# A change to a kernel

A Trainium2 kernel in raw Bass. Each change is traced through the code before it is run; then its result is given, and at the end why.

## The kernel

This version passes the check below. Parts that the changes do not touch are left out, as marked.

~~~python
import concourse.bass as bass
from concourse import mybir
from contextlib import ExitStack
def gnn_gin_then_relational_kernel(
    nc: bass.Bass,
    x: bass.AP,
    src: bass.AP,
    dst: bass.AP,
    edge_type: bass.AP,
    w1: bass.AP,
    b1: bass.AP,
    w2: bass.AP,
# ... lines 13 to 23 left out
):
# ... lines 25 to 30 left out
    ds = bass.ds
    P = 128
    N, D = x.shape
    E = src.shape[0]
    R = w_rel.shape[0]
    EPS = 1e-5
    BLOCKS = -(-N // P)
    NPAD = BLOCKS * P
    TAIL = N - (BLOCKS - 1) * P
    CHUNKS = -(-E // P)
    GROUP = 4
    RING = 32
    HALF = RING // 2
    GROUPS = RING // GROUP
    ITERS = -(-(CHUNKS + BLOCKS - 1) // RING)
    SLOTS = ITERS * RING
    SCOLS = -(-SLOTS // P)
    SLAST = SLOTS - (SCOLS - 1) * P
    BUCKETS = BLOCKS + 1
    PAD_DST = BLOCKS * P
    ECOLS = CHUNKS
# ... lines 52 to 55 left out
    BANK = 512
    NBANKS = -(-NPAD // BANK)
    CW = [(c * BANK, min(BANK, N - c * BANK)) for c in range(NBANKS)]
    TPB = BANK // P
    RO = R * D
    YW = 416
    YPAIRS = RO // (2 * YW)
    BPAIRS = 4
# ... lines 64 to 68 left out
    slot_types = nc.dram_tensor("slot_types", (SLOTS, P), bf16, kind="Internal").ap()
    table = nc.dram_tensor("table", (N, RO), f32, kind="Internal").ap()
    table_rows = table.rearrange("n (r o) -> (n r) o", o=D)
# ... lines 72 to 74 left out
    with ctx:
        def sb(name, shape, dt):
            return ctx.enter_context(nc.sbuf_tensor(name, shape, dt))
        def sem(name):
            return ctx.enter_context(nc.semaphore(name))
        iota_i = sb("iota_i", [P, P], i32)
        part_i = sb("part_i", [P, SCOLS], i32)
        iota_row = sb("iota_row", [P, P], f32)
        slot_no = sb("slot_no", [P, SCOLS], f32)
# ... lines 84 to 89 stand in the diff
        wroot_sb = sb("wroot_sb", [P, D], f32)
        wres_sb = sb("wres_sb", [P, D], f32)
        wrel_sb = sb("wrel_sb", [P, R, D], f32)
        vec = sb("vec", [P, 8], f32)
        V_B1, V_B2, V_G0, V_E0, V_BIAS, V_BRES, V_G1, V_E1 = range(8)
        bias_sum = sb("bias_sum", [P, 1], f32)
        eps_sb = sb("eps_sb", [P, 1], f32)
        counts = sb("counts", [P, BUCKETS + 1], f32)
        tot = sb("tot", [P, BUCKETS + 1], f32)
        zeros = sb("zeros", [P, BUCKETS], f32)
        ends = sb("ends", [P, BUCKETS], f32)
        starts = sb("starts", [P, BUCKETS], f32)
        ends_i = sb("ends_i", [P, BUCKETS], i32)
        starts_i = sb("starts_i", [P, BUCKETS], i32)
# ... lines 104 to 113 left out
        block_base = sb("block_base", [P, SCOLS], f32)
        block_col = sb("block_col", [P, SCOLS], f32)
# ... lines 116 to 118 left out
        type_rows = sb("type_rows", [P, SCOLS, P], bf16)
        src_t = sb("src_t", [P, SLOTS], i32)
        key_t = sb("key_t", [P, SLOTS], i32)
        dloc_t = sb("dloc_t", [P, SLOTS + GROUP], f32)
        type_t = sb("type_t", [P, SLOTS + GROUP], f32)
        xT = sb("xT", [P, NPAD], f32)
        x1T = sb("x1T", [P, NPAD], f32)
        rel_count = sb("rel_count", [R, NPAD], f32)
        idx_now = sb("idx_now", [P, RING], i32)
# ... lines 128 to 134 left out
        flat = stage[:, :, :].rearrange("p a b -> p (a b)")
        hT = flat[:, 0:NPAD]
        gT = flat[:, NPAD:2 * NPAD]
        sqT = flat[:, 2 * NPAD:3 * NPAD]
        x_in = flat[:, 3 * NPAD:4 * NPAD].rearrange("p (t f) -> p t f", f=P)
        y_out = x_in
        base = 4 * NPAD
        slot_rows = flat[:, base:base + SCOLS * 3 * P].bitcast(i32).rearrange("p (j k e) -> p j k e", j=SCOLS, k=3)
        base += SCOLS * 3 * P
        slot_vals = flat[:, base:base + 4 * SCOLS * P].rearrange("p (k j e) -> p k j e", k=4, j=SCOLS)
        K_SRC, K_DLOC, K_TYPE, K_KEY = range(4)
        def prep(n):
            a = 2 * NPAD + n * ECOLS
            return flat[:, a:a + ECOLS]
        edge_data = flat[:, 2 * NPAD:2 * NPAD + 3 * ECOLS].bitcast(i32).rearrange("p (k e) -> p k e", k=3)
        dst_i = edge_data[:, 1, :]
        dst_next = prep(3).bitcast(i32)
# ... lines 152 to 158 stand in the diff
        pos_i = flat[:, 3 * ECOLS:4 * ECOLS].bitcast(i32)
        hi_i = flat[:, 4 * ECOLS:5 * ECOLS].bitcast(i32)
        hi_f = flat[:, 5 * ECOLS:6 * ECOLS]
        addr_i = flat[:, 6 * ECOLS:9 * ECOLS].bitcast(i32).rearrange("p (k e) -> p k e", k=3)
        bucket_off = sb("bucket_off", [P, BUCKETS], f32)
        scat_idx = sb("scat_idx", [P, 3], i32)
# ... lines 165 to 170 stand in the diff
        bn_ms = sb("bn_ms", [P, 1], f32)
        bn_shift = sb("bn_shift", [P, 1], f32)
        ps = ctx.enter_context(nc.psum_tensor("ps", [P, 8 * BANK], f32))
        acc = ps[:, 0:NBANKS * BANK]
# ... lines 175 to 180 stand in the diff
        s_const = sem("s_const")
        s_dst0 = sem("s_dst0")
        s_dst = sem("s_dst")
        s_pad = sem("s_pad")
        s_edges = sem("s_edges")
        s_x = sem("s_x")
        s_w = sem("s_w")
        s_wrel = sem("s_wrel")
        s_cnt = sem("s_cnt")
        s_tot = sem("s_tot")
        s_flag = sem("s_flag")
        s_chunk = sem("s_chunk")
# ... lines 193 to 199 stand in the diff
        s_valt = sem("s_valt")
        s_tables = sem("s_tables")
        s_xtp = sem("s_xtp")
        s_xt = sem("s_xt")
# ... lines 204 to 208 left out
        s_idx = sem("s_idx")
        s_row = [sem(f"s_row{j}") for j in range(RING)]
        s_slot = sem("s_slot")
        s_onehot = sem("s_onehot")
        s_cmm = sem("s_cmm")
        s_cadd = sem("s_cadd")
# ... lines 215 to 217 left out
        s_m2 = sem("s_m2")
        s_h2 = sem("s_h2")
        s_var = sem("s_var")
        s_sd = sem("s_sd")
# ... lines 222 to 230 stand in the diff
        s_tile = sem("s_tile")
        s_ymm = sem("s_ymm")
        s_ya = sem("s_ya")
        s_yd = sem("s_yd")
        s_st = [[sem(f"s_st{a}{b}") for b in range(2)] for a in range(2)]
        s_tbc = [sem(f"s_tbc{h}") for h in range(2)]
        s_toh = sem("s_toh")
        s_oh = sem("s_oh")
        s_inv = sem("s_inv")
# ... lines 240 to 247 stand in the diff
        PE, DVE = mybir.EngineType.PE, mybir.EngineType.DVE
        def slot_columns(nc, engine, s0):
            return nc.values_load_multi_w_load_instructions(
                offs[0:1, ds(s0, GROUP)], engines=[engine], min_val=0, max_val=NPAD - P,
                skip_runtime_bounds_check_because="offs holds min(block, BLOCKS - 1) * P")[1]
        block = ctx.enter_context(nc.Block())
        @block.sync
        def _(sp):
            for a in range(2):
                for b in range(2):
                    sp.sem_inc(s_st[a][b], 16)
            sp.wait_ge(s_dst0, 1)
            sp.dma_start(dst_i[0:EP, :], dst[0:EFULL].rearrange("(p e) -> p e", e=ECOLS)).then_inc(s_dst, 16)
            sp.dma_start(dst_i[EP:EP + 1, 0:EREST], dst[EFULL:E].rearrange("(p e) -> p e", p=1)).then_inc(s_dst, 16)
            sp.dma_start(dst_next[0:EP, :], dst[1:EFULL + 1].rearrange("(p e) -> p e", e=ECOLS)).then_inc(s_dst, 16)
# ... lines 263 to 269 left out
            sp.wait_ge(s_pad, 2)
            sp.dma_start(edges3[CHUNKS - 1:CHUNKS, :, CREST:P], pad_edges[:, :, :]).then_inc(s_edges, 16)
            sp.dma_start(x_in[:, 0:BLOCKS - 1, :],
                         x[0:(BLOCKS - 1) * P, :].rearrange("(t p) f -> p t f", p=P)).then_inc(s_x, 16)
            sp.dma_start(x_in[0:TAIL, BLOCKS - 1, :], x[(BLOCKS - 1) * P:N, :]).then_inc(s_x, 16)
            sp.wait_ge(s_trows, SCOLS)
            sp.dma_start(slot_types[0:(SCOLS - 1) * P, :].rearrange("(j p) e -> p j e", p=P),
                         type_rows[:, 0:SCOLS - 1, :]).then_inc(s_tdram, 16)
            sp.dma_start(slot_types[(SCOLS - 1) * P:SLOTS, :],
                         type_rows[0:SLAST, SCOLS - 1, :]).then_inc(s_tdram, 16)
            def store_tile(t, row, tt, n):
                for hf in range(2):
                    sp.wait_ge(s_ya, t * HPAIR + (3 if hf == 0 else 5) + 2)
                    sp.nop(nofuse=True)
                    sp.wait_ge(s_yd, t * HPAIR + (2 if hf == 0 else 5) + 2)
# ... lines 285 to 287 left out
            with sp.Fori(0, YLOOPS) as it:
                for tt in range(2):
                    store_tile(it * 2 + tt, it * 2 * P + tt * P, tt, P)
            store_tile(BLOCKS - 1, (BLOCKS - 1) * P, 0, TAIL)
            types_flat = slot_types.rearrange("s e -> (s e)")
            def load_types(it, h):
                sp.dma_start(type_bc[:, h, :],
                             types_flat[ds(it * (RING * P) + h * (HALF * P), HALF * P)].partition_broadcast(R)
                             ).then_inc(s_tbc[h], 16)
            sp.wait_ge(s_tdram, 32)
            for h in range(2):
                load_types(0, h)
            with sp.Fori(1, ITERS) as it:
                for h in range(2):
                    sp.wait_ge(s_toh, it * GROUPS + (h + 1) * (GROUPS // 2) - GROUPS)
# ... lines 303 to 309 stand in the diff
                else:
                    sp.dma_start(out[n0:N, :], y_out[0:w, c * TPB, :]).then_inc(s_out, 16)
            sp.wait_ge(s_out, 16 * NBANKS)
            for a in range(2):
                for b in range(2):
                    stores = YLOOPS + (1 if a == 0 else 0)
                    sp.wait_ge(s_st[a][b], 16 + 16 * stores)
        @block.gpsimd
        def _(pool):
            nc.gpsimd.iota(iota_i[:, :], [[1, P]], base=0, channel_multiplier=0)
            nc.gpsimd.iota(part_i[:, :], [[P, SCOLS]], base=0, channel_multiplier=1).then_inc(s_iota, 1)
# ... lines 321 to 326 left out
            with pool.If(unordered > 0):
# ... lines 328 to 330 left out
                for k, arr in ((0, src), (2, edge_type)):
                    pool.dma_start(edge_data[0:EP, k, :],
                                   arr[0:EFULL].rearrange("(p e) -> p e", e=ECOLS)).then_inc(s_sdata, 16)
# ... lines 334 to 337 left out
                with pool.Fori(0, ECOLS) as q:
                    nc.gpsimd.tensor_copy(scat_idx[:, :], addr_i[:, :, ds(q, 1)].rearrange("p k e -> p (k e)"))
                    nc.gpsimd.tensor_copy(scat_val[:, :],
                                          edge_data[:, :, ds(q, 1)].rearrange("p k e -> p (k e)")).then_inc(s_scopy, 1)
# ... lines 342 to 347 left out
                    pool.wait_ge(s_scat, q * 48 + 48)
                    pool.nop(nofuse=True)
            pool.wait_ge(s_chunk, 1)
            for j in range(SCOLS):
# ... lines 352 to 379 stand in the diff
                act.dma_start(tile[:, :], wsrc[:, :]).then_inc(s_w, 16)
            act.dma_start(wrel_sb[:, :, :], w_rel.rearrange("r i o -> i r o")).then_inc(s_wrel, 16)
            for c in range(NBANKS):
# ... lines 383 to 390 stand in the diff
            for c, (n0, w) in enumerate(CW):
                act.wait_ge(s_m1, c + 1)
                nc.scalar.activation(gT[:, n0:n0 + w], bank(c, w), ACT.Relu,
                                     bias=vec[:, V_B1:V_B1 + 1]).then_inc(s_h1, 1)
            for c, (n0, w) in enumerate(CW):
# ... lines 396 to 416 stand in the diff
                for q in range(0, YPAIRS, 2):
                    act.wait_ge(s_ymm, t * YPAIRS + q + 1)
                    if q in (0, 6):
                        act.wait_ge(s_st[tt][q // HPAIR], it * 16 + 16)
                    nc.scalar.copy(stage[0:n, tt, q * 2 * YW:(q + 1) * 2 * YW].rearrange("p (b c) -> p b c", b=2),
                                   bank_pair((tt * YPAIRS + q) % BPAIRS)[0:n]).then_inc(s_ya, 1)
                    if q == 0 and more:
                        nc.scalar.copy(x1_tile[:, 1 - tt, :], x1T[:, ds((t + 1) * P, P)]).then_inc(s_tile, 1)
            with act.Fori(0, YLOOPS) as it:
# ... lines 426 to 444 stand in the diff
            def link(ins):
# ... lines 446 to 456 stand in the diff
            dve.wait_ge(s_iota, 1)
# ... lines 458 to 474 stand in the diff
            link(nc.vector.tensor_tensor_scan(ends[:, :], zeros[:, :], tot[:, 0:BUCKETS], 0.0, ALU.add, ALU.add))
            link(nc.vector.tensor_tensor(starts[:, :], ends[:, :], tot[:, 0:BUCKETS], ALU.subtract))
            link(nc.vector.tensor_tensor(bucket_off[:, :], starts[:, :], aux[:, P:P + BUCKETS], ALU.add))
            link(nc.vector.tensor_scalar(ends_i[:, :], ends[:, :], float(P - 1), None, ALU.add))
            link(nc.vector.tensor_copy(starts_i[:, :], starts[:, :]))
            link(nc.vector.tensor_scalar(ends_i[:, :], ends_i[:, :], P.bit_length() - 1, None, ALU.arith_shift_right))
            link(nc.vector.tensor_scalar(starts_i[:, :], starts_i[:, :], P.bit_length() - 1, None,
                                         ALU.arith_shift_right))
            link(nc.vector.tensor_tensor(span[:, :], ends_i[:, :], starts_i[:, :], ALU.subtract))
            link(nc.vector.memset(nslots[:, :], 0.0))
            link(nc.vector.scalar_tensor_tensor(nslots[:, 0:BLOCKS], tot[:, 0:BLOCKS], 0.0, span[:, 0:BLOCKS],
                                                ALU.is_gt, ALU.mult))
            link(nc.vector.tensor_tensor_scan(slot_end[:, :], zeros[:, :], nslots[:, :], 0.0, ALU.add, ALU.add))
            link(nc.vector.tensor_tensor(shift[:, :], nslots[:, :], slot_end[:, :], ALU.subtract))
            link(nc.vector.tensor_tensor(shift[:, :], shift[:, :], starts_i[:, :], ALU.add))
            for j in range(SCOLS):
                last = nc.vector.tensor_scalar(cmp[:, j, :], slot_end[:, :], slot_no[:, j:j + 1], 0.0,
                                               ALU.is_le, ALU.add, accum_out=slot_block[:, j:j + 1])
            link(last)
            for j in range(SCOLS):
                last = nc.vector.scalar_tensor_tensor(pick[:, j, :], iota_row[:, 0:BUCKETS], slot_block[:, j:j + 1],
                                                      shift[:, :], ALU.is_equal, ALU.mult,
                                                      accum_out=slot_shift[:, j:j + 1])
# ... lines 498 to 502 left out
            nc.vector.tensor_scalar(block_col[:, :], slot_block[:, :], float(BLOCKS - 1), float(P),
                                    ALU.min, ALU.mult).then_inc(s_bcol, 1)
            unordered = dve.value_load(flag[0:1, 0:1], min_val=0, max_val=E)
            with dve.If(unordered > 0):
                nc.vector.memset(zrow, 0.0)
                nc.vector.memset(pos, 0.0).then_inc(s_dsort, 1)
                with dve.Fori(0, BUCKETS) as b:
                    dve.wait_ge(s_dsort, b * 4 + 1)
                    nc.vector.tensor_scalar(mask, block_f, iota_row[:, ds(b, 1)], None,
                                            ALU.is_equal).then_inc(s_dsort, 1)
                    dve.wait_ge(s_dsort, b * 4 + 2)
                    nc.vector.tensor_tensor_scan(rank, zrow, mask, 0.0, ALU.add, ALU.add).then_inc(s_dsort, 1)
                    dve.wait_ge(s_dsort, b * 4 + 3)
                    nc.vector.scalar_tensor_tensor(rank, rank, bucket_off[:, ds(b, 1)], mask,
                                                   ALU.add, ALU.mult).then_inc(s_dsort, 1)
                    dve.wait_ge(s_dsort, b * 4 + 4)
                    nc.vector.tensor_tensor(pos, pos, rank, ALU.add).then_inc(s_dsort, 1)
                done = BUCKETS * 4 + 1
                dve.wait_ge(s_dsort, done)
                nc.vector.tensor_scalar(pos, pos, -1.0, None, ALU.add).then_inc(s_dsort, 1)
# ... lines 523 to 530 left out
                nc.vector.scalar_tensor_tensor(pos, hi_f, float(2 * P), pos, ALU.mult,
                                               ALU.add).then_inc(s_dsort, 1)
                dve.wait_ge(s_dsort, done + 5)
                for k in range(3):
                    last = nc.vector.tensor_scalar(addr_i[:, k, :], pos, float(k * P), None, ALU.add)
# ... lines 536 to 557 stand in the diff
                    onehot[:, par], iota_row[:, :].unsqueeze(1).to_broadcast([P, GROUP, P]),
                    dloc_t[:, ds(s0, GROUP)].unsqueeze(2).to_broadcast([P, GROUP, P]), ALU.is_equal)
            def slot_onehots(s0, par):
                node_onehot(s0, par)
                nc.vector.tensor_tensor(
                    onetype[:, par], iota_row[:, 0:R].unsqueeze(1).to_broadcast([P, GROUP, R]),
                    type_t[:, ds(s0, GROUP)].unsqueeze(2).to_broadcast([P, GROUP, R]),
                    ALU.is_equal).then_inc(s_onehot, 1)
            slot_onehots(0, 0)
            with dve.Fori(0, ITERS) as it:
                for g in range(GROUPS):
                    grp = it * GROUPS + g
                    s0 = it * RING + g * GROUP
                    cols = slot_columns(nc, DVE, s0)
                    dve.wait_ge(s_slot, grp * GROUP + RING)
                    slot_onehots(s0 + GROUP, 1 - g % 2)
                    dve.wait_ge(s_cmm, grp + 1)
                    for j in range(GROUP):
                        dve.wait_ge(s_cadd, grp * GROUP + j + 1)
# ... lines 577 to 613 stand in the diff
                        dve.wait_ge(s_st[tt][q // HPAIR], it * 16 + 16)
# ... lines 615 to 626 stand in the diff
                    par = g % 2
                    h, gh = divmod(g, GROUPS // 2)
                    if gh == 0:
                        dve.wait_ge(s_tbc[h], it * 16 + 16)
                    nc.vector.tensor_scalar(type_oh[:, par, :], type_bc[:, h, gh * GROUP * P:(gh + 1) * GROUP * P],
                                            slot_no[0:R, 0:1], None, ALU.is_equal).then_inc(s_toh, 1)
                    dve.wait_ge(s_slot, grp * GROUP + RING - GROUP + SLOTS)
                    node_onehot(it * RING + g * GROUP, par).then_inc(s_oh, 1)
                    dve.wait_ge(s_oh, grp + 1)
                    dve.wait_ge(s_wmm, grp + 1)
# ... lines 637 to 676 stand in the diff
                    par = g % 2
                    s0 = it * RING + g * GROUP
                    cols = slot_columns(nc, PE, s0)
                    pe.wait_ge(s_onehot, grp + 1)
                    pe.wait_ge(s_cadd, grp * GROUP + 1)
                    for j in range(GROUP):
                        last = nc.tensor.matmul(aux[0:R, j * P:(j + 1) * P], onetype[:, par, j, :],
                                                onehot[:, par, j, :], start=True, stop=True, skip_group_check=True)
                    last.then_inc(s_cmm, 1)
                    for j in range(GROUP):
                        pe.wait_ge(s_row[g * GROUP + j], it * 16 + 16)
                        nc.tensor.matmul(acc[:, ds(cols[j], P)], rows[:, g * GROUP + j, :], onehot[:, par, j, :],
                                         start=False, stop=False, skip_group_check=True).then_inc(s_slot, 1)
            pe.wait_ge(s_w, 16 * 12)
            for c, (n0, w) in enumerate(CW):
                pe.wait_ge(s_h, c + 1)
                nc.tensor.matmul(bank(c, w), w1_sb[:, :], hT[:, n0:n0 + w], start=True, stop=True).then_inc(s_m1, 1)
# ... lines 694 to 709 stand in the diff
                pe.wait_ge(s_tile, t + 1)
                for q in range(YPAIRS):
                    pe.wait_ge(s_ya if q % 2 == 0 else s_yd, t * HPAIR + q // 2 + 1)
                    dest = bank_pair((tt * YPAIRS + q) % BPAIRS)
                    for b in range(2):
                        col = (2 * q + b) * YW
                        last = nc.tensor.matmul(dest[0:n, b, :], x1_tile[:, tt, 0:n], wrel_flat[:, col:col + YW],
                                                start=True, stop=True)
                    last.then_inc(s_ymm, 1)
            with pe.Fori(0, YLOOPS) as it:
                for tt in range(2):
                    table_tile(it * 2 + tt, tt, P)
            table_tile(BLOCKS - 1, 0, TAIL)
            pe.wait_ge(s_ya, 2 + BLOCKS * HPAIR)
            pe.wait_ge(s_yd, 2 + BLOCKS * HPAIR)
# ... lines 725 to 730 left out
            def edge_weights(cols, par):
                for j in range(GROUP):
                    last = nc.tensor.matmul(aux[:, j * P:(j + 1) * P], type_oh[:, par, j * P:(j + 1) * P],
                                            rel_count[:, ds(cols[j], P)], start=True, stop=True,
                                            skip_group_check=True)
                last.then_inc(s_wmm, 1)
            pe.wait_ge(s_toh, 1)
            pe.wait_ge(s_wgt, 1)
            edge_weights(slot_columns(nc, PE, 0), 0)
            with pe.Fori(0, ITERS) as it:
                for g in range(GROUPS):
                    grp = it * GROUPS + g
                    par = g % 2
                    s0 = it * RING + g * GROUP
                    cols = slot_columns(nc, PE, s0)
                    pe.wait_ge(s_wgt, grp + 2)
                    pe.wait_ge(s_toh, grp + 2)
                    edge_weights(slot_columns(nc, PE, s0 + GROUP), 1 - par)
                    for j in range(GROUP):
# ... lines 750 to 762 stand in the diff
        'L1_gnn_gamma', 'L1_gnn_beta']
_OUTS = [((3125, 128), 'float32')]
def kernel(**inputs):
# ... lines 766 to 775 left out
    for i, (shape, dtype) in enumerate(_OUTS):
# ... lines 777 to 782 left out
~~~

## The check

Each version is built for the chip and then run in the instruction-level simulator with its race detector on. The run must end, and the outputs must be finite and agree with the reference within bounds. A version can fail by a data race, a semaphore race, a deadlock, NaN or inf, wrong values, a read of memory that it has not written, or a refusal by the build. The simulator fills memory that was never written with NaN and refuses most reads of bytes that still belong to an earlier tile.

## Change 1, to the kernel above

~~~diff
--- before.py
+++ after.py
@@ -84,6 +84,7 @@
         ident = sb("ident", [P, P], f32)
         before = sb("before", [P, P], f32)
         ones = sb("ones", [P, P], f32)
+        center = sb("center", [P, P], f32)
         avg = sb("avg", [P, P], f32)
         w1_sb = sb("w1_sb", [P, D], f32)
         w2_sb = sb("w2_sb", [P, D], f32)
@@ -152,7 +153,7 @@
         block_i = prep(4).bitcast(i32)
         block_f = prep(5)
         mask = prep(6)
-        lane = prep(7)
+        lanes = flat[:, 0:2 * NPAD].bitcast(bf16)[:, 0:BUCKETS * ECOLS].rearrange("p (b e) -> p b e", b=BUCKETS)
         rank = flat[:, 0:ECOLS]
         pos = flat[:, ECOLS:2 * ECOLS]
         zrow = flat[:, 2 * ECOLS:3 * ECOLS]
@@ -165,6 +166,12 @@
         scat_val = sb("scat_val", [P, 3], i32)
         bn6 = sb("bn6", [P, NBANKS, 6], f32)
         bn2 = sb("bn2", [P, 2], f32)
+        ln_sd = sb("ln_sd", [P, BLOCKS], f32)
+        ln_rs = sb("ln_rs", [P, BLOCKS], f32)
+        ln_nb = sb("ln_nb", [P, BLOCKS], f32)
+        ln6 = sb("ln6", [P, BLOCKS, 6], f32)
+        ln2 = sb("ln2", [P, BLOCKS, 2], f32)
+        shift_c = sb("shift_c", [P, 1], f32)
         bn_sd = sb("bn_sd", [P, 1], f32)
         bn_rs = sb("bn_rs", [P, 1], f32)
         bn_scale = sb("bn_scale", [P, 1], f32)
@@ -175,6 +182,10 @@
         aux = ps[:, 7 * BANK:8 * BANK]
         def bank(c, w=BANK):
             return ps[:, c * BANK:c * BANK + w]
+        def node_tiles(c):
+            return c * TPB, -(-CW[c][1] // P), min(P, CW[c][1])
+        def node_var(c):
+            return bank(c, node_tiles(c)[1])
         def bank_pair(n):
             return ps[:, 2 * BANK * n:2 * BANK * (n + 1)].rearrange("p (b c) -> p b c", b=2)[:, :, 0:YW]
         s_iota = sem("s_iota")
@@ -193,7 +204,7 @@
         s_bcol = sem("s_bcol")
         s_offp = sem("s_offp")
         s_off = sem("s_off")
-        s_srows = sem("s_srows")
+        s_srows = [sem(f"s_srows{j}") for j in range(SCOLS)]
         s_vals = sem("s_vals")
         s_trows = sem("s_trows")
         s_tdram = sem("s_tdram")
@@ -222,9 +233,15 @@
         s_scale = sem("s_scale")
         s_bn = sem("s_bn")
         s_u = sem("s_u")
-        s_mean = sem("s_mean")
+        s_eps = sem("s_eps")
+        s_ct = sem("s_ct")
+        s_ctc = sem("s_ctc")
+        s_cc = sem("s_cc")
+        s_lrs = sem("s_lrs")
+        s_lbc = sem("s_lbc")
+        s_lvar = sem("s_lvar")
+        s_o = sem("s_o")
         s_cent = sem("s_cent")
-        s_sq = sem("s_sq")
         s_msq = sem("s_msq")
         s_lsd = sem("s_lsd")
         s_ln = sem("s_ln")
@@ -240,8 +257,6 @@
         s_wmm = sem("s_wmm")
         s_wgt = sem("s_wgt")
         s_zt = sem("s_zt")
-        s_oa = sem("s_oa")
-        s_od = sem("s_od")
         s_out = sem("s_out")
         s_dve = sem("s_dve")
         s_dsort = sem("s_dsort")
@@ -303,7 +318,7 @@
                     sp.nop(nofuse=True)
                     load_types(it, h)
             for c, (n0, w) in enumerate(CW):
-                sp.wait_ge(s_oa if c % 2 == 0 else s_od, c // 2 + 1)
+                sp.wait_ge(s_o, c + 1)
                 if w == BANK:
                     sp.dma_start(out[n0:n0 + w, :].rearrange("(t p) f -> p t f", p=P),
                                  y_out[:, c * TPB:(c + 1) * TPB, :]).then_inc(s_out, 16)
@@ -352,28 +367,26 @@
                 n = P if j < SCOLS - 1 else SLAST
                 pool.indirect_dma_start(slot_rows[0:n, j, :, :].rearrange("p k e -> p (k e)"), None, edges[:, :],
                                         bass.IndirectOffsetOnAxis(ap=slot_chunk_i[0:n, j:j + 1], axis=0)
-                                        ).then_inc(s_srows, 16)
-            def gather_layer(layer, source, index):
+                                        ).then_inc(s_srows[j], 16)
+            def gather_layer(layer, source):
                 with pool.Fori(0, ITERS) as it:
                     for h in range(2):
-                        pool.wait_ge(s_slot, it * RING + (h + 1) * HALF + layer * SLOTS)
-                        nc.gpsimd.tensor_copy(idx_now[:, h * HALF:(h + 1) * HALF],
-                                              index[:, ds(it * RING + h * HALF, HALF)]).then_inc(s_idx, 1)
                         pool.wait_ge(s_idx, it * 2 + h + 1 + layer * 2 * ITERS)
                         pool.nop(nofuse=True)
                         for j in range(h * HALF, (h + 1) * HALF):
                             pool.indirect_dma_start(rows[:, j, :], None, source,
                                                     bass.IndirectOffsetOnAxis(ap=idx_now[:, j:j + 1], axis=0)
                                                     ).then_inc(s_row[j], 16)
-            pool.wait_ge(s_tables, 4)
-            gather_layer(0, x[:, :], src_t)
+            gather_layer(0, x[:, :])
             for a in range(2):
                 for b in range(2):
                     stores = YLOOPS + (1 if a == 0 else 0)
                     pool.wait_ge(s_st[a][b], 16 + 16 * stores)
-            gather_layer(1, table_rows, key_t)
+            gather_layer(1, table_rows)
         @block.scalar
         def _(act):
+            act.wait_ge(s_eps, 1)
+            nc.scalar.activation(bn_sd[:, :], eps_sb[:, :], ACT.Sqrt).then_inc(s_sd, 1)
             for n, vsrc in enumerate((b1, b2, gamma0, beta0, bias, b_res, gamma1, beta1)):
                 act.dma_start(vec[:, n:n + 1], vsrc.rearrange("(p o) -> p o", o=1)).then_inc(s_w, 16)
             for tile, wsrc in ((w1_sb, w1), (w2_sb, w2), (wroot_sb, w_root), (wres_sb, w_res)):
@@ -383,8 +396,15 @@
                 w = min(BANK, NPAD - c * BANK)
                 act.wait_ge(s_xtp, c + 1)
                 nc.scalar.copy(xT[:, c * BANK:c * BANK + w], bank(c, w)).then_inc(s_xt, 1)
+            def put_indices(layer, index):
+                with act.Fori(0, ITERS) as it:
+                    for h in range(2):
+                        act.wait_ge(s_slot, it * RING + (h + 1) * HALF + layer * SLOTS)
+                        nc.scalar.copy(idx_now[:, h * HALF:(h + 1) * HALF],
+                                       index[:, ds(it * RING + h * HALF, HALF)]).then_inc(s_idx, 1)
+            act.wait_ge(s_tables, 1)
+            put_indices(0, src_t)
             act.wait_ge(s_w, 16 * 12)
-            act.wait_ge(s_const, 1)
             act.wait_ge(s_slot, RING + SLOTS)
             for c, (n0, w) in enumerate(CW):
                 nc.scalar.copy(hT[:, n0:n0 + w], bank(c, w)).then_inc(s_h, 1)
@@ -396,21 +416,27 @@
                 act.wait_ge(s_m2, c + 1)
                 nc.scalar.activation(hT[:, n0:n0 + w], bank(c, w), ACT.Relu,
                                      bias=vec[:, V_B2:V_B2 + 1]).then_inc(s_h2, 1)
-            def normalise(layer, func):
+            def batch_sd(layer):
                 act.wait_ge(s_var, layer + 1)
                 nc.scalar.activation(bn_sd[:, :], bn2[:, 1:2], ACT.Sqrt, bias=eps_sb[:, :]).then_inc(s_sd, 1)
-                act.wait_ge(s_scale, layer + 1)
-                for c, (n0, w) in enumerate(CW):
-                    nc.scalar.activation(hT[:, n0:n0 + w], hT[:, n0:n0 + w], func,
-                                         bias=bn_shift[:, :], scale=bn_scale[:, :]).then_inc(s_bn, 1)
-                for c, (n0, w) in enumerate(CW):
-                    act.wait_ge(s_cent, layer * NBANKS + c + 1)
-                    nc.scalar.activation(sqT[:, n0:n0 + w], hT[:, n0:n0 + w], ACT.Square).then_inc(s_sq, 1)
-                for c, (n0, w) in enumerate(CW):
-                    act.wait_ge(s_msq, layer * NBANKS + c + 1)
-                    nc.scalar.activation(sqT[:, n0:n0 + w], bank(c, w), ACT.Sqrt,
-                                         bias=eps_sb[:, :]).then_inc(s_lsd, 1)
-            normalise(0, ACT.Identity)
+            def node_sd(c, var):
+                t0, k, n = node_tiles(c)
+                nc.scalar.activation(ln_sd[0:n, t0:t0 + k], var[0:n], ACT.Sqrt,
+                                     bias=eps_sb[0:n, :]).then_inc(s_lsd, 1)
+            batch_sd(0)
+            act.wait_ge(s_ct, 1)
+            nc.scalar.copy(shift_c[:, :], aux[:, 0:1]).then_inc(s_ctc, 1)
+            act.wait_ge(s_ctc, 1)
+            for c, (n0, w) in enumerate(CW):
+                act.wait_ge(s_cent, c + 1)
+                nc.scalar.activation(sqT[:, n0:n0 + w], bank(c, w), ACT.Square, bias=shift_c[:, :])
+                nc.scalar.activation(hT[:, n0:n0 + w], bank(c, w), ACT.Identity,
+                                     bias=shift_c[:, :]).then_inc(s_cc, 1)
+                if c > 0:
+                    act.wait_ge(s_msq, c)
+                    node_sd(c - 1, node_var(c - 1))
+            act.wait_ge(s_msq, NBANKS)
+            node_sd(NBANKS - 1, node_var(NBANKS - 1))
             act.wait_ge(s_ln, NBANKS)
             nc.scalar.copy(x1_tile[:, 0, :], x1T[:, 0:P]).then_inc(s_tile, 1)
             def empty_tile(t, it, tt, n, more):
@@ -426,19 +452,27 @@
                 for tt in range(2):
                     empty_tile(it * 2 + tt, it, tt, P, True)
             empty_tile(BLOCKS - 1, YLOOPS, 0, TAIL, False)
+            act.wait_ge(s_tables, 4)
+            put_indices(1, key_t)
             act.wait_ge(s_slot, RING + 2 * SLOTS)
             for c, (n0, w) in enumerate(CW):
                 nc.scalar.activation(hT[:, n0:n0 + w], bank(c, w), ACT.Identity,
                                      bias=bias_sum[:, :]).then_inc(s_h2, 1)
-            normalise(1, ACT.Relu)
-            for c in range(0, NBANKS, 2):
-                act.wait_ge(s_zt, c + 1)
-                w = CW[c][1]
-                if w == BANK:
-                    nc.scalar.copy(y_out[:, c * TPB:(c + 1) * TPB, :],
-                                   bank(c).rearrange("p (t f) -> p t f", f=P)).then_inc(s_oa, 1)
-                else:
-                    nc.scalar.copy(y_out[0:w, c * TPB, :], bank(c)[0:w, 0:P]).then_inc(s_oa, 1)
+            batch_sd(1)
+            act.wait_ge(s_scale, 2)
+            for c, (n0, w) in enumerate(CW):
+                nc.scalar.activation(hT[:, n0:n0 + w], hT[:, n0:n0 + w], ACT.Relu,
+                                     bias=bn_shift[:, :], scale=bn_scale[:, :]).then_inc(s_bn, 1)
+            for c in range(NBANKS):
+                t0, k, n = node_tiles(c)
+                act.wait_ge(s_lvar, c + 1)
+                node_sd(c, ln2[:, t0:t0 + k, 1])
+                act.wait_ge(s_lrs, NBANKS + c + 1)
+                for t in range(k):
+                    last = nc.scalar.activation(y_out[0:n, t0 + t, :], bank(c)[0:n, t * P:(t + 1) * P], ACT.Identity,
+                                                bias=ln_nb[0:n, t0 + t:t0 + t + 1],
+                                                scale=ln_rs[0:n, t0 + t:t0 + t + 1])
+                last.then_inc(s_o, 1)
         @block.vector
         def _(dve):
             chain = [0]
@@ -446,11 +480,11 @@
                 chain[0] += 1
                 ins.then_inc(s_dve, 1)
                 dve.wait_ge(s_dve, chain[0])
+            nc.vector.memset(eps_sb[:, :], EPS).then_inc(s_eps, 1)
             nc.vector.memset(dst_i, PAD_DST)
             nc.vector.memset(dst_next, PAD_DST).then_inc(s_dst0, 1)
             nc.vector.memset(ones[:, :], 1.0)
             nc.vector.memset(avg[:, :], 1.0 / D)
-            nc.vector.memset(eps_sb[:, :], EPS)
             nc.vector.memset(zeros[:, :], 0.0)
             nc.vector.memset(x1T[:, N:NPAD], 0.0)
             nc.vector.memset(rel_count[:, :], 0.0).then_inc(s_cadd, 1)
@@ -458,17 +492,17 @@
             link(nc.vector.tensor_copy(iota_row[:, :], iota_i[:, :]))
             link(nc.vector.tensor_copy(slot_no[:, :], part_i[:, :]))
             nc.vector.tensor_scalar(before[:, :], iota_row[:, :], slot_no[:, 0:1], None, ALU.is_gt)
-            nc.vector.tensor_scalar(ident[:, :], iota_row[:, :], slot_no[:, 0:1], None,
-                                    ALU.is_equal).then_inc(s_const, 1)
+            link(nc.vector.tensor_scalar(ident[:, :], iota_row[:, :], slot_no[:, 0:1], None, ALU.is_equal))
+            nc.vector.tensor_scalar(center[:, :], ident[:, :], -1.0 / D, None, ALU.add).then_inc(s_const, 1)
             dve.wait_ge(s_dst, 64)
             link(nc.vector.tensor_scalar(block_i, dst_i, P.bit_length() - 1, None, ALU.arith_shift_right))
             link(nc.vector.tensor_copy(block_f, block_i))
             link(nc.vector.tensor_tensor(mask, dst_next, dst_i, ALU.is_lt))
             nc.vector.tensor_reduce(counts[:, BUCKETS:BUCKETS + 1], mask, AX.X, ALU.add)
             for b in range(BUCKETS):
-                link(nc.vector.tensor_scalar(lane, block_f, float(b), 0.0, ALU.is_equal, ALU.add,
-                                             accum_out=counts[:, b:b + 1]))
-            dve.sem_inc(s_cnt, 1)
+                last = nc.vector.tensor_scalar(lanes[:, b, :], block_f, float(b), 0.0, ALU.is_equal, ALU.add,
+                                               accum_out=counts[:, b:b + 1])
+            last.then_inc(s_cnt, 1)
             dve.wait_ge(s_tot, 1)
             link(nc.vector.tensor_copy(tot[:, :], aux[:, 0:BUCKETS + 1]))
             nc.vector.tensor_copy(flag[0:1, 0:1], tot[0:1, BUCKETS:BUCKETS + 1]).then_inc(s_flag, 1)
@@ -536,22 +570,36 @@
                 last.then_inc(s_pos, 1)
             dve.wait_ge(s_offp, 1)
             nc.vector.tensor_copy(offs[0:1, :], aux[0:1, :]).then_inc(s_off, 1)
-            dve.wait_ge(s_srows, 16 * SCOLS)
+            nc.vector.memset(dloc_t[:, SLOTS:], -1.0)
+            nc.vector.memset(type_t[:, SLOTS:], -1.0)
+            def slot_values(k):
+                for j in range(SCOLS):
+                    n = P if j < SCOLS - 1 else SLAST
+                    r, v = slot_rows[0:n, j], slot_vals[0:n, k, j]
+                    if k == K_SRC:
+                        dve.wait_ge(s_srows[j], 16)
+                        last = nc.vector.tensor_copy(v, r[:, 0])
+                    elif k == K_DLOC:
+                        last = nc.vector.tensor_scalar(v, r[:, 1], block_base[0:n, j:j + 1], None, ALU.subtract)
+                    elif k == K_TYPE:
+                        last = nc.vector.tensor_copy(v, r[:, 2])
+                    else:
+                        last = nc.vector.scalar_tensor_tensor(v, r[:, 0], float(R), r[:, 2], ALU.mult, ALU.add)
+                last.then_inc(s_vals, 1)
+            def slot_table(k, tab):
+                dve.wait_ge(s_valt, k + 1)
+                nc.vector.tensor_copy(tab[:, 0:SLOTS], aux[:, 0:SLOTS]).then_inc(s_tables, 1)
+            slot_values(K_SRC)
+            slot_values(K_DLOC)
+            slot_table(K_SRC, src_t)
+            slot_values(K_TYPE)
+            slot_table(K_DLOC, dloc_t)
+            slot_values(K_KEY)
+            slot_table(K_TYPE, type_t)
             for j in range(SCOLS):
                 n = P if j < SCOLS - 1 else SLAST
-                r = slot_rows[0:n, j]
-                v = slot_vals[0:n]
-                nc.vector.tensor_copy(v[:, K_SRC, j], r[:, 0])
-                nc.vector.tensor_scalar(v[:, K_DLOC, j], r[:, 1], block_base[0:n, j:j + 1], None, ALU.subtract)
-                nc.vector.tensor_copy(v[:, K_TYPE, j], r[:, 2])
-                nc.vector.scalar_tensor_tensor(v[:, K_KEY, j], r[:, 0], float(R), r[:, 2], ALU.mult,
-                                               ALU.add).then_inc(s_vals, 1)
-                nc.vector.tensor_copy(type_rows[0:n, j], r[:, 2]).then_inc(s_trows, 1)
-            nc.vector.memset(dloc_t[:, SLOTS:], -1.0)
-            nc.vector.memset(type_t[:, SLOTS:], -1.0)
-            for k, (tab) in enumerate((src_t, dloc_t, type_t, key_t)):
-                dve.wait_ge(s_valt, k + 1)
-                nc.vector.tensor_copy(tab[:, 0:SLOTS], bank(k, SLOTS)).then_inc(s_tables, 1)
+                nc.vector.tensor_copy(type_rows[0:n, j], slot_rows[0:n, j, 2]).then_inc(s_trows, 1)
+            slot_table(K_KEY, key_t)
             dve.wait_ge(s_tables, 4)
             def node_onehot(s0, par):
                 return nc.vector.tensor_tensor(
@@ -577,37 +625,39 @@
                         dest = rel_count[:, ds(cols[j], P)]
                         nc.vector.tensor_tensor(dest, dest, aux[0:R, j * P:(j + 1) * P],
                                                 ALU.add).then_inc(s_cadd, 1)
-            def normalise(layer, gam, bet, resid, dest):
+            dve.wait_ge(s_cadd, 1 + SLOTS)
+            nc.vector.tensor_scalar(rel_count[:, :], rel_count[:, :], 1.0, None, ALU.max).then_inc(s_inv, 1)
+            dve.wait_ge(s_w, 16 * 12)
+            nc.vector.tensor_tensor(bias_sum[:, :], vec[:, V_BIAS:V_BIAS + 1], vec[:, V_BRES:V_BRES + 1], ALU.add)
+            def batch_norm(layer, gam, bet):
                 for c, (n0, w) in enumerate(CW):
                     dve.wait_ge(s_h2, layer * NBANKS + c + 1)
                     last = nc.vector.bn_stats(bn6[:, c, :], hT[:, n0:n0 + w])
                 link(last)
-                link(nc.vector.bn_aggr(bn2[:, :], bn6[:, :, :].rearrange("p c s -> p (c s)")))
-                dve.sem_inc(s_var, 1)
-                dve.wait_ge(s_sd, layer + 1)
+                nc.vector.bn_aggr(bn2[:, :], bn6[:, :, :].rearrange("p c s -> p (c s)")).then_inc(s_var, 1)
+                dve.wait_ge(s_sd, layer + 2)
                 link(nc.vector.reciprocal(bn_rs[:, :], bn_sd[:, :]))
                 link(nc.vector.tensor_tensor(bn_scale[:, :], bn_rs[:, :], vec[:, gam:gam + 1], ALU.mult))
                 link(nc.vector.tensor_tensor(bn_ms[:, :], bn2[:, 0:1], bn_scale[:, :], ALU.mult))
                 nc.vector.tensor_tensor(bn_shift[:, :], vec[:, bet:bet + 1], bn_ms[:, :],
                                         ALU.subtract).then_inc(s_scale, 1)
-                for c, (n0, w) in enumerate(CW):
-                    dve.wait_ge(s_bn, layer * NBANKS + c + 1)
-                    nc.vector.tensor_tensor(hT[:, n0:n0 + w], hT[:, n0:n0 + w], resid[:, n0:n0 + w],
-                                            ALU.add).then_inc(s_u, 1)
-                for c, (n0, w) in enumerate(CW):
-                    dve.wait_ge(s_mean, layer * NBANKS + c + 1)
-                    nc.vector.tensor_tensor(hT[:, n0:n0 + w], hT[:, n0:n0 + w], bank(c, w),
-                                            ALU.subtract).then_inc(s_cent, 1)
-                for c, (n0, w) in enumerate(CW):
-                    dve.wait_ge(s_lsd, layer * NBANKS + c + 1)
-                    link(nc.vector.reciprocal(sqT[:, n0:n0 + w], sqT[:, n0:n0 + w]))
-                    nc.vector.tensor_tensor(dest[:, n0:n0 + w], hT[:, n0:n0 + w], sqT[:, n0:n0 + w],
+            batch_norm(0, V_G0, V_E0)
+            for c, (n0, w) in enumerate(CW):
+                nc.vector.scalar_tensor_tensor(hT[:, n0:n0 + w], hT[:, n0:n0 + w], bn_scale[:, :], xT[:, n0:n0 + w],
+                                               ALU.mult, ALU.add).then_inc(s_u, 1)
+            for c in range(NBANKS + 1):
+                if c < NBANKS:
+                    t0, k, n = node_tiles(c)
+                    dve.wait_ge(s_lsd, c + 1)
+                    nc.vector.reciprocal(ln_rs[0:n, t0:t0 + k], ln_sd[0:n, t0:t0 + k]).then_inc(s_lrs, 1)
+                if c > 0:
+                    n0, w = CW[c - 1]
+                    dve.wait_ge(s_lbc, c)
+                    nc.vector.tensor_tensor(x1T[:, n0:n0 + w], hT[:, n0:n0 + w], bank(c - 1, w),
                                             ALU.mult).then_inc(s_ln, 1)
-            normalise(0, V_G0, V_E0, xT, x1T)
-            nc.vector.tensor_tensor(bias_sum[:, :], vec[:, V_BIAS:V_BIAS + 1], vec[:, V_BRES:V_BRES + 1], ALU.add)
-            link(nc.vector.tensor_scalar(rel_count[:, :], rel_count[:, :], 1.0, None, ALU.max))
-            nc.vector.reciprocal(rel_count[:, :], rel_count[:, :]).then_inc(s_wgt, 1)
             def empty_tile(t, it, tt, n):
+                part = rel_count[:, ds(t * P, P)]
+                nc.vector.reciprocal(part, part).then_inc(s_inv, 1)
                 for q in range(1, YPAIRS, 2):
                     dve.wait_ge(s_ymm, t * YPAIRS + q + 1)
                     if q in (1, 5):
@@ -615,12 +665,15 @@
                     nc.vector.tensor_copy(
                         stage[0:n, tt, q * 2 * YW:(q + 1) * 2 * YW].rearrange("p (b c) -> p b c", b=2),
                         bank_pair((tt * YPAIRS + q) % BPAIRS)[0:n]).then_inc(s_yd, 1)
+            dve.wait_ge(s_inv, 1)
             dve.sem_inc(s_yd, 2)
             dve.sem_inc(s_ya, 2)
             with dve.Fori(0, YLOOPS) as it:
                 for tt in range(2):
                     empty_tile(it * 2 + tt, it, tt, P)
             empty_tile(BLOCKS - 1, YLOOPS, 0, TAIL)
+            dve.wait_ge(s_inv, 1 + BLOCKS)
+            dve.sem_inc(s_wgt, 1)
             with dve.Fori(0, ITERS) as it:
                 for g in range(GROUPS):
                     grp = it * GROUPS + g
@@ -637,40 +690,62 @@
                     nc.vector.tensor_tensor(onehot[:, par], onehot[:, par],
                                             aux.rearrange("p (g n) -> p g n", g=GROUP), ALU.mult).then_inc(s_wgt, 1)
             dve.sem_inc(s_toh, 1)
-            normalise(1, V_G1, V_E1, x1T, gT)
-            for c in range(1, NBANKS, 2):
-                dve.wait_ge(s_zt, c + 1)
-                nc.vector.tensor_copy(y_out[:, c * TPB:(c + 1) * TPB, :],
-                                      bank(c).rearrange("p (t f) -> p t f", f=P)).then_inc(s_od, 1)
+            def norm_scale(c):
+                t0, k, n = node_tiles(c)
+                dve.wait_ge(s_lsd, NBANKS + c + 1)
+                link(nc.vector.reciprocal(ln_rs[0:n, t0:t0 + k], ln_sd[0:n, t0:t0 + k]))
+                nc.vector.scalar_tensor_tensor(ln_nb[0:n, t0:t0 + k], ln2[0:n, t0:t0 + k, 0], -1.0,
+                                               ln_rs[0:n, t0:t0 + k], ALU.mult, ALU.mult).then_inc(s_lrs, 1)
+            batch_norm(1, V_G1, V_E1)
+            for c in range(NBANKS + 1):
+                if c < NBANKS:
+                    n0, w = CW[c]
+                    dve.wait_ge(s_bn, c + 1)
+                    nc.vector.tensor_tensor(hT[:, n0:n0 + w], hT[:, n0:n0 + w], x1T[:, n0:n0 + w],
+                                            ALU.add).then_inc(s_u, 1)
+                if c > 0:
+                    t0, k, n = node_tiles(c - 1)
+                    dve.wait_ge(s_zt, c)
+                    for t in range(k):
+                        last = nc.vector.bn_stats(ln6[0:n, t0 + t, :], bank(c - 1)[0:n, t * P:(t + 1) * P])
+                    link(last)
+                    for t in range(k):
+                        last = nc.vector.bn_aggr(ln2[0:n, t0 + t, :], ln6[0:n, t0 + t, :])
+                    last.then_inc(s_lvar, 1)
+                if c > 1:
+                    norm_scale(c - 2)
+            norm_scale(NBANKS - 1)
         @block.tensor
         def _(pe):
             pe.wait_ge(s_const, 1)
-            pe.wait_ge(s_cnt, 1)
-            nc.tensor.matmul(aux[:, 0:BUCKETS + 1], ones[:, :], counts[:, :], start=True, stop=True)
-            nc.tensor.matmul(aux[:, P:P + BUCKETS], before[:, :], counts[:, 0:BUCKETS],
-                             start=True, stop=True).then_inc(s_tot, 1)
-            pe.wait_ge(s_bcol, 1)
-            for j in range(SCOLS):
-                last = nc.tensor.matmul(aux[0:1, j * P:(j + 1) * P], block_col[:, j:j + 1], ident[:, :],
-                                        start=True, stop=True)
-            last.then_inc(s_offp, 1)
-            pe.wait_ge(s_vals, SCOLS)
-            for k in range(4):
-                for j in range(SCOLS):
-                    n = P if j < SCOLS - 1 else SLAST
-                    last = nc.tensor.transpose(bank(k)[:, j * P:j * P + n], slot_vals[0:n, k, j, :], ident[0:n, 0:n])
-                last.then_inc(s_valt, 1)
             pe.wait_ge(s_x, 32)
-            pe.wait_ge(s_tables, 4)
             for t in range(BLOCKS):
                 n = P if t < BLOCKS - 1 else TAIL
                 last = nc.tensor.matmul(acc[:, t * P:(t + 1) * P], x_in[0:n, t, :], ident[0:n, :],
                                         start=(t % TPB == 0), stop=False, skip_group_check=True)
                 if t % TPB == TPB - 1 or t == BLOCKS - 1:
                     last.then_inc(s_xtp, 1)
+            pe.wait_ge(s_cnt, 1)
+            nc.tensor.matmul(aux[:, 0:BUCKETS + 1], ones[:, :], counts[:, :], start=True, stop=True)
+            nc.tensor.matmul(aux[:, P:P + BUCKETS], before[:, :], counts[:, 0:BUCKETS],
+                             start=True, stop=True).then_inc(s_tot, 1)
             pe.wait_ge(s_xt, NBANKS)
             pe.sem_inc(s_slot, RING)
+            pe.wait_ge(s_bcol, 1)
+            for j in range(SCOLS):
+                last = nc.tensor.matmul(aux[0:1, j * P:(j + 1) * P], block_col[:, j:j + 1], ident[:, :],
+                                        start=True, stop=True)
+            last.then_inc(s_offp, 1)
             pe.wait_ge(s_off, 1)
+            for k in range(4):
+                pe.wait_ge(s_vals, k + 1)
+                if k > 0:
+                    pe.wait_ge(s_tables, k)
+                for j in range(SCOLS):
+                    n = P if j < SCOLS - 1 else SLAST
+                    last = nc.tensor.transpose(aux[:, j * P:j * P + n], slot_vals[0:n, k, j, :], ident[0:n, 0:n])
+                last.then_inc(s_valt, 1)
+            pe.wait_ge(s_tables, 4)
             with pe.Fori(0, ITERS) as it:
                 for g in range(GROUPS):
                     grp = it * GROUPS + g
@@ -694,16 +769,28 @@
             for c, (n0, w) in enumerate(CW):
                 pe.wait_ge(s_h1, c + 1)
                 nc.tensor.matmul(bank(c, w), w2_sb[:, :], gT[:, n0:n0 + w], start=True, stop=True).then_inc(s_m2, 1)
-            def normalise(layer):
-                for c, (n0, w) in enumerate(CW):
-                    pe.wait_ge(s_u, layer * NBANKS + c + 1)
-                    nc.tensor.matmul(bank(c, w), avg[:, :], hT[:, n0:n0 + w],
-                                     start=True, stop=True).then_inc(s_mean, 1)
-                for c, (n0, w) in enumerate(CW):
-                    pe.wait_ge(s_sq, layer * NBANKS + c + 1)
-                    nc.tensor.matmul(bank(c, w), avg[:, :], sqT[:, n0:n0 + w],
-                                     start=True, stop=True).then_inc(s_msq, 1)
-            normalise(0)
+            pe.wait_ge(s_scale, 1)
+            nc.tensor.matmul(aux[:, 0:1], center[:, :], bn_shift[:, :], start=True, stop=True).then_inc(s_ct, 1)
+            for c, (n0, w) in enumerate(CW):
+                pe.wait_ge(s_u, c + 1)
+                nc.tensor.matmul(bank(c, w), center[:, :], hT[:, n0:n0 + w], start=True, stop=True).then_inc(s_cent, 1)
+            for c in range(NBANKS + 1):
+                if c < NBANKS:
+                    t0, k, n = node_tiles(c)
+                    pe.wait_ge(s_cc, c + 1)
+                    for t in range(k):
+                        col = node_var(c)[0:n, t:t + 1]
+                        last = nc.tensor.matmul(col, sqT[:, (t0 + t) * P:(t0 + t) * P + n], avg[:, 0:1],
+                                                start=True, stop=True, skip_group_check=True)
+                    last.then_inc(s_msq, 1)
+                if c > 0:
+                    t0, k, n = node_tiles(c - 1)
+                    pe.wait_ge(s_lrs, c)
+                    for t in range(k):
+                        last = nc.tensor.matmul(bank(c - 1)[:, t * P:t * P + n],
+                                                ln_rs[0:n, t0 + t:t0 + t + 1].to_broadcast([n, P]), ident[0:n, 0:n],
+                                                start=True, stop=True, skip_group_check=True)
+                    last.then_inc(s_lbc, 1)
             wrel_flat = wrel_sb[:, :, :].rearrange("p r o -> p (r o)")
             pe.wait_ge(s_wrel, 16)
             def table_tile(t, tt, n):
@@ -750,13 +837,12 @@
                         pe.wait_ge(s_row[g * GROUP + j], it * 16 + 16 + 16 * ITERS)
                         nc.tensor.matmul(acc[:, ds(cols[j], P)], rows[:, g * GROUP + j, :], onehot[:, par, j, :],
                                          start=False, stop=False, skip_group_check=True).then_inc(s_slot, 1)
-            normalise(1)
-            for c, (n0, w) in enumerate(CW):
-                pe.wait_ge(s_ln, NBANKS + c + 1)
-                for t in range(-(-w // P)):
-                    n = min(P, w - t * P)
+            for c, (n0, w) in enumerate(CW):
+                pe.wait_ge(s_u, NBANKS + c + 1)
+                t0, k, n = node_tiles(c)
+                for t in range(k):
                     last = nc.tensor.transpose(bank(c)[0:n, t * P:(t + 1) * P],
-                                               gT[:, n0 + t * P:n0 + t * P + n], ident[:, :])
+                                               hT[:, n0 + t * P:n0 + t * P + n], ident[:, :])
                 last.then_inc(s_zt, 1)
 _INS = ['x', 'src', 'dst', 'edge_type_65', 'L0_gnn_w1', 'L0_gnn_b1', 'L0_gnn_w2', 'L0_gnn_b2', 'L0_gnn_gamma',
         'L0_gnn_beta', 'L1_gnn_W_rel', 'L1_gnn_W_root', 'L1_gnn_bias', 'L1_gnn_W_res', 'L1_gnn_b_res',
~~~

### Trace

**Step 1, the diff in order.**
- New `center`, `ln_sd/ln_rs/ln_nb/ln6/ln2`, `shift_c`. `lane` becomes bf16 `lanes` over `flat[:, 0:2*NPAD]`.
- Semaphores: `s_srows` is split per j. `s_eps, s_ct, s_ctc, s_cc, s_lrs, s_lbc, s_lvar, s_o` are added. `s_mean, s_sq, s_oa, s_od` go.
- SP: output stores wait on `s_o`.
- Pool: index copies and the waits on `s_slot` and `s_tables` leave. ACT gains `put_indices`.
- ACT: an early Sqrt adds one to `s_sd`; both normalisations are rewritten.
- DVE: count links are dropped, slot values go by kind, tables come from `aux`, and the reciprocal of `rel_count` goes per tile.
- PE: the x transposes move first, slot transposes go into `aux`, and layer norm uses `center`.

**Step 2, sizes.** N=3125 gives BLOCKS=25, NPAD=3200, BUCKETS=26, NBANKS=7, a last width of 53 and TAIL=53. `acc` is banks 0-6 and `aux` is bank 7. A table row of SLOTS must fit one bank, so SLOTS ≤ 512, hence CHUNKS ≤ 488.

**Step 3, `lanes`.** Does it overrun? 26*488 = 12688 bf16 elements against 2*3200*2 = 12800, so it fits. `dst_i`, `block_f` and `mask` start at word 6400, so they are disjoint. `zrow`, `pos` and `rank` overlap it, but DVE writes them after `dve.wait_ge(s_tot, 1)`, which follows `s_cnt` from the last lane pass. The accumulator stays f32 in `counts`; only the 0/1 output is bf16. E is not printed, and a builder check on a bf16 output beside an f32 accumulator remains a small unknown.

**Step 4, constants.** `center` reads `ident` after a link. `s_const` is still one increment, after `ones`, `avg` and `before` in DVE's FIFO. ACT's first Sqrt waits for `s_eps`, so `eps_sb` is written.

**Step 5, PE start.** PE now needs `s_x` 32 before the counts. Could SP need something from the counts first? The printed waits before that DMA are `s_dst0` and `s_pad`; the writers of `s_pad` and lines 263-269 are left out. No printed line makes a cycle. `acc` is seeded with `start=(t % TPB == 0)`; no later `first_mm` touches banks 0-6 before the gather, since offsets and slot transposes go to bank 7. The sums therefore accumulate on x.

**Step 6, `aux` reuse.** DVE reads the totals and `aux[:, P:...]` before `block_col`, and PE waits for `s_bcol`. The offsets are copied before `s_off`, and PE waits for it. Transpose k waits for `s_vals` k+1 and, for k>0, `s_tables` k. DVE issues SRC, DLOC, table 0, TYPE, table 1, KEY, table 2, type rows, table 3. Table 0 needs only `s_vals` 1, table 3 needs 4 and has it. There is no cycle, and counting waits for `s_tables` 4. The first pass waits for every `s_srows[j]` at 16, which covers the later kinds.

**Step 7, indices through ACT.** Layer 0 waits for `s_tables` 1, when `src_t` is complete. At it=0, `s_slot` ≥ 16 and 32 are met by PE's `sem_inc(s_slot, RING)`. At it=1, h=0 it waits for 48: 16 matmuls have consumed rows 0-15, each after its `s_row`, so the gathers have finished reading `idx_now`. Pool waits for `s_idx` it*2+h+1 and inherits that order for `rows`. Layer 1 starts at 16+SLOTS, exactly when the first half of the last ring is consumed. `key_t` values are at most 3125*65 = 203125, exact in FP32. The copies precede no work that the gather loop needs from ACT, so no deadlock arises.

**Step 8, batch norm.** `s_sd` is 1 from the dummy, 2 for layer 0, 3 for layer 1; DVE waits `layer + 2`. DVE's read of `bn2` without a link is ordered through `s_var`, ACT and `s_sd`. `bn_scale` is linked before the fused multiply. Layer 0 leaves out the shift from hT, but `center` applied to `bn_shift` is added back by both ACT passes through `shift_c`, after `s_ctc`. The mathematics matches x minus its mean.

**Step 9, layer 0 pipeline.** PE fills bank c after `s_u` c+1. ACT reads it twice and rewrites hT after `s_cent`, when PE has read hT. PE writes variance columns after `s_cc` c+1, ACT reads them after `s_msq`, and DVE inverts after `s_lsd`. At c=1 PE publishes `s_msq` 2, then waits for `s_lrs` 1. ACT has published `s_cc` 2 and needs `s_msq` 1, and DVE needs `s_lsd` 2 before `s_lbc` 1. ACT reaches `s_lsd` 2 after `s_cc` 3 and `s_msq` 2, both available. The last trip (c=7) waits for `s_lrs` 7, given after ACT's trailing `node_sd`. The broadcast product has K=n, M=128, N=n; at the tail it gives [128,53], matching `w`. Repeated start flags in one bank are harmless as nothing accumulates there.

**Step 10, release of the table banks.** `dve.sem_inc(s_yd, 2)` is a sequencer action, and the `s_inv` 1 wait was met long ago. Can PE overwrite bank 6 while DVE still reads it? PE first executes `pe.wait_ge(s_tile, t + 1)`; ACT raises `s_tile` after `s_ln` 7. That closes it, and also protects hT and sqT under `stage`.

**Step 11, `rel_count`.** The maximum follows `s_cadd` 1+SLOTS, and the reciprocals follow `s_inv` 1. 24 looped tiles plus the last cover columns 0-3199; `s_inv` reaches 26 before `sem_inc(s_wgt, 1)`. PE reads only after `s_wgt`. `s_inv` already existed; no printed line of the earlier text increments it.

**Step 12, layer 1.** ACT's Relu pass runs after `s_scale` 2, and DVE adds `x1T` after `s_bn`. PE transposes on `s_u` 7+c+1, and DVE takes statistics after `s_zt`. `bn_aggr` follows a link. At c=2 DVE has published `s_lvar` 2 and waits for `s_lsd` 8, which ACT gives after `s_lvar` 1. ACT then waits for `s_lrs` 8, from the same `norm_scale(0)`. The final call covers bank 6. DVE has finished with bank c before ACT reads it for output, so the two never share it. `y_out` lies over stage words 9600-12799, whose stores Pool awaited before layer 1. Tail rows are 0-52 everywhere, equal to the store's `0:w`.

**Step 13, operands.** Each VectorE instruction has at most one PSUM input, and all start at partition 0. The stationary operand with step 0 is an ordinary free-dimension step; the Trainium skill does not say it is barred. SBUF growth is under 2 KiB per partition; the total cannot be formed.

**Step 14, weighing.** No fault follows from the printed lines. The riskiest new access is the table matmul over bank 6 after an unfenced `sem_inc`, closed by `s_tile` behind `s_ln`. The remaining doubts are hidden `s_pad` lines and builder checks. The forecast is a pass.

Verdict before the run: it passes the check (chance of passing: 82 in 100).

### Result

The version passed the check.

## Why change 1 passed

A near version failed with a data race:

~~~text
PsumBankConflict: PSUM bank conflict (core 0): Activation READ(ps) and the earlier PE WRITE(ps) both use PSUM bank 7, partitions 0-31, and nothing orders them: the earlier instruction is PE instruction #909 and engine Activation is only synchronized with PE instructions through #905.
Prior Instruction I-2516 :  PE Matmult out=[dt.float32@ps_set+3599:[[4096, 128], [1, 1]]] in=[dt.float32@avg_set:[[128, 128], [1, 1]], dt.float32@stage_set+7296:[[16640, 128], [1, 128]]] start_tensor_calc=True stop_tensor_calc=True tile_size=(128, 128) tile_position=(0, 0)  update:S[s_msq]++1
[cut]
~~~

From that version to this one:

~~~diff
--- before.py
+++ after.py
@@ -186,6 +186,5 @@
             return c * TPB, -(-CW[c][1] // P), min(P, CW[c][1])
         def node_var(c):
-            t0, k, _ = node_tiles(c)
-            return aux[:, 8 + t0:8 + t0 + k]
+            return bank(c, node_tiles(c)[1])
         def bank_pair(n):
             return ps[:, 2 * BANK * n:2 * BANK * (n + 1)].rearrange("p (b c) -> p b c", b=2)[:, :, 0:YW]
@@ -244,5 +243,4 @@
         s_o = sem("s_o")
         s_cent = sem("s_cent")
-        s_sq = sem("s_sq")
         s_msq = sem("s_msq")
         s_lsd = sem("s_lsd")
@@ -432,5 +430,5 @@
             for c, (n0, w) in enumerate(CW):
                 act.wait_ge(s_cent, c + 1)
-                nc.scalar.activation(sqT[:, n0:n0 + w], bank(c, w), ACT.Square, bias=shift_c[:, :]).then_inc(s_sq, 1)
+                nc.scalar.activation(sqT[:, n0:n0 + w], bank(c, w), ACT.Square, bias=shift_c[:, :])
                 nc.scalar.activation(hT[:, n0:n0 + w], bank(c, w), ACT.Identity,
                                      bias=shift_c[:, :]).then_inc(s_cc, 1)
@@ -777,9 +775,8 @@
                 pe.wait_ge(s_u, c + 1)
                 nc.tensor.matmul(bank(c, w), center[:, :], hT[:, n0:n0 + w], start=True, stop=True).then_inc(s_cent, 1)
-            pe.wait_ge(s_ctc, 1)
             for c in range(NBANKS + 1):
                 if c < NBANKS:
                     t0, k, n = node_tiles(c)
-                    pe.wait_ge(s_sq, c + 1)
+                    pe.wait_ge(s_cc, c + 1)
                     for t in range(k):
                         col = node_var(c)[0:n, t:t + 1]
@@ -789,5 +786,4 @@
                 if c > 0:
                     t0, k, n = node_tiles(c - 1)
-                    pe.wait_ge(s_cc, c)
                     pe.wait_ge(s_lrs, c)
                     for t in range(k):
~~~

The delicate place is layer norm's two-stage pipeline. PE computes variance columns for group c+1 while ACT may still take the square root of group c.

`return bank(c, node_tiles(c)[1])` gives each group its own bank, and `pe.wait_ge(s_cc, c + 1)` holds PE off bank c until both ACT passes over it are done. ACT's `act.wait_ge(s_msq, c)` then orders the square root after the write. PE's broadcast into that bank waits on `s_lrs`, which follows `s_lsd`.

The near version put all variances in bank 7 through `aux[:, 8 + t0:8 + t0 + k]`. Its blamed write is at column 3599 = 3584 + 15, so tile 7. The input offset agrees: 7296 − 6400 = 896 = 7·128. That is the last matmul of group 1, #909. ACT was synchronized only through #905, the end of group 0, so the unnamed read is likely `node_sd(0, ...)`. The columns differ, but the bank is the same.

The rule comes from the message, and the Trainium skill's PSUM page agrees: two engines on one bank and quadrant collide even at disjoint columns. A chip run of the near version was not run; that page describes an error and wrong data.

The trace in hindsight. Step 9 decided it: PE writes variances "after `s_cc` c+1", ACT reads "after `s_msq`", and the broadcast waits on `s_lrs`. It gave the waits within each bank, but did not ask whether group c+1's write shares a bank with group c's read. Step 14 ranked bank 6 behind `s_tile` as riskiest instead; that closure is sound.

Step 3 is false in "`dst_i`, `block_f` and `mask` start at word 6400": they start at 6400 + ECOLS, 6400 + 5·ECOLS and 6400 + 6·ECOLS. `lanes` still ends below them, at 12688 / 2 = 6344 words at most.

Step 5 rested on left-out `s_pad` lines and step 3 on an unprinted E. The pass settles both doubts for the checker, as well as the bf16 lane output and the step-0 stationary operand.

To carry over. When a change pipelines small PSUM results between PE and ACT, check by bank, not by column, that the producer's next write avoids the bank the consumer still reads, and that the reused bank's earlier readers are awaited.
